# Retuning the first attention sweep: which ring slot ScalarE scores, and when TensorE transposes the first-layer rows

A Trainium2 kernel in raw Bass, reviewed for correctness before it was run.

## The reference

~~~python
import numpy as np
import jax
import jax.numpy as jnp
def _softmax(x, axis=-1):
    return jax.nn.softmax(x, axis=axis)
def _gelu(x):
    return jax.nn.gelu(x, approximate=True)
def _silu(x):
    return jax.nn.silu(x)
def _sigmoid(x):
    return jax.nn.sigmoid(x)
def _layernorm(x, axis=-1, eps=1e-05):
    m = jnp.mean(x, axis=axis, keepdims=True)
    v = jnp.var(x, axis=axis, keepdims=True)
    return (x - m) / jnp.sqrt(v + eps)
def _scatter_add(tgt, idx, src, axis=0):
    return tgt.at[idx].add(src)
def _segment_sum(src, seg, n):
    return jax.ops.segment_sum(src, seg, n)
kernel_name = 'mk_adj_resnorm_d2_adj_r2_3bf313'
def setup_inputs(seed: int=0):
    np.random.seed(seed)
    _w = jnp.asarray
    def _rec_inputs():
        import jax
        import jax.numpy as jnp
        _gk = jax.random.key(seed)
        x = -0.0005207 + 1.001 * jax.random.normal(jax.random.fold_in(_gk, 1), (4096, 128), jnp.float32)
        _w = (1.0 + jnp.arange(4096, dtype=jnp.float32)) ** (-0.5)
        _w = _w / _w.mean()
        _pij = jnp.clip(0.00390625 * _w[:, None] * _w[None, :], 0.0, 1.0)
        _a = jax.random.uniform(jax.random.fold_in(_gk, 2), (4096, 4096)) < _pij
        _af = _a.astype(jnp.float32)
        adj = _af
        return (x, adj)
    x, adj = _rec_inputs()
    def _L0_gnn_setup():
        import jax, jax.numpy as jnp
        import numpy as np
        N = 4096
        DIN = 128
        DOUT = 128
        EDGE_P = 0.004
        key = jax.random.key(seed)
        k1, k2, k3, k4, k5 = jax.random.split(key, 5)
        h = jax.random.normal(k1, (N, DIN), dtype=jnp.float32)
        adj = (jax.random.uniform(k2, (N, N)) < EDGE_P).astype(jnp.float32)
        xav_w = float(np.sqrt(6.0 / (DIN + DOUT)))
        weight = jax.random.uniform(k3, (DIN, DOUT), minval=-xav_w, maxval=xav_w, dtype=jnp.float32)
        xav_a = float(np.sqrt(6.0 / (DOUT + 1)))
        a_l = jax.random.uniform(k4, (DOUT,), minval=-xav_a, maxval=xav_a, dtype=jnp.float32)
        a_r = jax.random.uniform(k5, (DOUT,), minval=-xav_a, maxval=xav_a, dtype=jnp.float32)
        b = jnp.zeros((DOUT,), dtype=jnp.float32)
        return {'h': h, 'adj': adj, 'weight': weight, 'a_l': a_l, 'a_r': a_r, 'b': b}
    _L0_gnn_all = _L0_gnn_setup()
    _L0_gnn_in = {k: v for k, v in _L0_gnn_all.items() if k in ('weight', 'a_l', 'a_r', 'b')}
    del _L0_gnn_all
    def _L1_gnn_setup():
        import jax, jax.numpy as jnp
        import numpy as np
        N = 4096
        IN_F = 128
        OUT_F = 128
        ATTN_DIM = 2
        NEG_INF = -1e+18
        key = jax.random.key(seed)
        k1, k2, k3, k4, k5 = jax.random.split(key, 5)
        node_feats = jax.random.normal(k1, (N, IN_F), dtype=jnp.float32)
        Ahat = (jax.random.uniform(k2, (N, N)) < 0.01).astype(jnp.float32)
        Ahat = Ahat.at[jnp.arange(N), jnp.arange(N)].set(1.0)
        bound_w = 1.0 / np.sqrt(IN_F)
        bound_wa = 1.0 / np.sqrt(OUT_F)
        bound_a = 1.0 / np.sqrt(2 * ATTN_DIM)
        w = jax.random.uniform(k3, (IN_F, OUT_F), minval=-bound_w, maxval=bound_w, dtype=jnp.float32)
        w_a = jax.random.uniform(k4, (OUT_F, ATTN_DIM), minval=-bound_wa, maxval=bound_wa, dtype=jnp.float32)
        a = jax.random.uniform(k5, (2 * ATTN_DIM, 1), minval=-bound_a, maxval=bound_a, dtype=jnp.float32)
        return {'node_feats': node_feats, 'Ahat': Ahat, 'w': w, 'w_a': w_a, 'a': a}
    _L1_gnn_all = _L1_gnn_setup()
    _L1_gnn_in = {k: v for k, v in _L1_gnn_all.items() if k in ('w', 'w_a', 'a')}
    del _L1_gnn_all
    return {'x': x, 'adj': adj, 'L0_gnn_weight': _L0_gnn_in['weight'], 'L0_gnn_a_l': _L0_gnn_in['a_l'], 'L0_gnn_a_r': _L0_gnn_in['a_r'], 'L0_gnn_b': _L0_gnn_in['b'], 'L1_gnn_w': _L1_gnn_in['w'], 'L1_gnn_w_a': _L1_gnn_in['w_a'], 'L1_gnn_a': _L1_gnn_in['a']}
def reference(x, adj, L0_gnn_weight, L0_gnn_a_l, L0_gnn_a_r, L0_gnn_b, L1_gnn_w, L1_gnn_w_a, L1_gnn_a):
    import jax
    import jax.numpy as jnp
    def _L0_gnn_ref(h, adj, weight, a_l, a_r, b):
        import jax, jax.numpy as jnp
        import numpy as np
        N = 4096
        DIN = 128
        DOUT = 128
        EDGE_P = 0.004
        x = h @ weight
        el = x @ a_l
        er = x @ a_r
        mask = adj != 0
        scores = el[:, None] + er[None, :]
        attn = jnp.exp(jax.nn.leaky_relu(scores, negative_slope=0.2))
        attn = jnp.where(mask, attn, 0.0)
        denom = jnp.maximum(attn.sum(axis=-1, keepdims=True), 1e-12)
        A = attn / denom
        out = A @ x + b
        return out
    def _L1_gnn_ref(node_feats, Ahat, w, w_a, a):
        import jax, jax.numpy as jnp
        import numpy as np
        N = 4096
        IN_F = 128
        OUT_F = 128
        ATTN_DIM = 2
        NEG_INF = -1e+18
        h_prime = node_feats @ w
        h_reduced = h_prime @ w_a
        f_src = (h_reduced @ a[:ATTN_DIM]).squeeze(-1)
        f_dst = (h_reduced @ a[ATTN_DIM:]).squeeze(-1)
        e = f_src[:, None] + f_dst[None, :]
        masked_e = jnp.where(Ahat > 0, e, NEG_INF)
        attn_scores = jax.nn.softmax(masked_e, axis=-1)
        out = attn_scores @ h_prime
        return jax.nn.relu(out)
    x = _layernorm(x + _L0_gnn_ref(x, adj, L0_gnn_weight, L0_gnn_a_l, L0_gnn_a_r, L0_gnn_b), axis=-1)
    x = _layernorm(x + _L1_gnn_ref(x, adj, L1_gnn_w, L1_gnn_w_a, L1_gnn_a), axis=-1)
    return x
_drawn_inputs = setup_inputs
def setup_inputs(seed=0):
    import zlib
    import numpy as np
    out = dict(_drawn_inputs(seed))
    spreads = {'L0_gnn_b': (0.0, 0.1)}
    factors = {'L1_gnn_w_a': 4.115, 'L1_gnn_a': 8.0}
    for name, (base, spread) in spreads.items():
        noise = np.random.default_rng([zlib.crc32(name.encode()), seed]).standard_normal(out[name].shape)
        drawn = base * np.exp(spread * noise) if base else spread * noise
        out[name] = jnp.asarray(drawn.astype(out[name].dtype))
    for name, factor in factors.items():
        out[name] = (out[name] * factor).astype(out[name].dtype)
    return out
~~~

## The kernel before

This version passed the check below.

Parts that the change does not touch are left out, as marked.

~~~python
from contextlib import ExitStack
import numpy as np
import concourse.bass as bass
from concourse import mybir
ALU = mybir.AluOpType
ACT = mybir.ActivationFunctionType
F32 = mybir.dt.float32
F16 = mybir.dt.float16
BF16 = mybir.dt.bfloat16
I8 = mybir.dt.int8
I32 = mybir.dt.int32
AX = mybir.AxisListType
P = 128
N = 4096
D = 128
DA = D + 1
DV = D + 2
TILES = N // P
HALF = N // 2
HB = HALF // P
QB = HB // 2
RING = 4
STEP = 2 * RING
TURNS = TILES // RING
AHEAD = 2
BANK = 512
PER_BANK = BANK // DA
BANKS = -(-HB // PER_BANK)
SLOTS = BANKS * PER_BANK
H_GROUPS = -(-TILES // 3)
START = H_GROUPS + 1
GROUP = 4
GROUPS = TILES // GROUP
FIN = 4
A_GROUPS = GROUPS // 2
ACT_SLOT = 2
RESIDENT = TILES // 2
SWEEPS0 = 2
L1 = 2
SLOPE = 0.2
EPS = 1e-5
TINY = 1e-12
LOG2E = 1.4426950408889634
LN2_HI = 355.0 / 512.0
LN2_LO = -2.12194440e-4
EXPONENT = 1 << 23
EXP_MASK = 0x7F800000
V_SCALE = 13
W_WIDTHS = [D + 2, D, D, D, D, P, 2, P, 1]
W_AT = [sum(W_WIDTHS[:k]) for k in range(len(W_WIDTHS) + 1)]
W_COLS = W_AT[-1]
NEG_INF = -1e18
WARM_UP = 12
TE_LOW, TE_HIGH = 47.0, 187.0
class Chain:
    def __init__(self, eng, sem, call, per):
        self.eng, self.sem, self.call, self.per, self.k = eng, sem, call, per, 0
    def inc(self, ins):
        self.k += 1
        ins.then_inc(self.sem, 1)
    def wait(self):
        self.eng.wait_ge(self.sem, self.call * self.per + self.k)
    def step(self, ins):
        self.inc(ins)
        self.wait()
    def end(self):
        assert self.k == self.per, (self.k, self.per)
class Tile:
    def __init__(self, w, base, i=0, step=0):
        self.w, self.base = w, base
        self.fixed = step == 0
        self.jt = base + i * step
        self.n = w * TILES + self.jt
        self.slot = base % RING
        self.turn = w * TURNS + base // RING + i * (step // RING)
        self.resident = base % 2 == 1
        self.half = base // 2 + i * (step // 2)
        self.again_slot = base // 2 % RING
        self.again_turn = base // STEP + i * (step // STEP)
        self.first = self.fixed and base == 0
        self.last = self.fixed and base == TILES - 1
        self.at = (i, step)
    def ahead(self, k):
        if self.fixed and self.base + k >= TILES:
            return Tile(self.w + 1, self.base + k - TILES)
        return Tile(self.w, self.base + k, *self.at)
def turns(eng, w, lo, hi, tile, step=RING, before=None):
    with eng.Fori(0, (hi - lo) // step) as i:
        for u in range(step):
            if before and u % RING == 0:
                before(i * (step // RING) + u // RING)
            tile(Tile(w, lo + u, i, step))
def build(nc, adjT, adj, xT, x, weights_d, out):
    with ExitStack() as ctx:
        def sb(name, shape, dt=F32):
            return ctx.enter_context(nc.sbuf_tensor(name, shape, dt))
        def sem(name):
            return ctx.enter_context(nc.semaphore(name))
        signs = sb("signs", [P, RESIDENT, N], I8)
        adj_ring = sb("adj_ring", [P, RING, HALF])
        pair = sb("pair", [P, RING, HALF])
        pair16 = pair[:, :, :].bitcast(BF16)
        V = sb("V", [P, TILES * 2 * DV], F16)
        V_v = V[:, :].rearrange("p (t c) -> p t c", c=2 * DV)
        elb = [V[:, h * HB * 2 * DV:h * HB * 2 * DV + 2 * HALF].bitcast(F32) for h in range(2)]
        haug = sb("haug", [P, TILES, DA])
        obuf = haug[:, 0:HB, 0:D]
        fin = haug[:, HB:2 * HB, 0:D]
        xs = sb("xs", [P, TILES, D])
        read0 = sb("read0", [P, HB - BANKS // 2 * PER_BANK, D])
        xT_sb = signs[:, RESIDENT - 4:RESIDENT, :].rearrange("p t n -> p (t n)").bitcast(F32)
        weights = sb("weights", [P, W_COLS])
        w0, w0T, w1_sb, w1T_sb, bb, ident, alr, waT_f, adst_f = (
            weights[:, a:z] for a, z in zip(W_AT, W_AT[1:]))
        waT, adst = waT_f[0:2, :], adst_f[0:2, :]
        wad = sb("wad", [P, 1])
        wf = sb("wf", [P, 1])
        ones = sb("ones", [P, D])
        walb = sb("walb", [P, P])
        xmb = sb("xmb", [P, P])
        zeros = sb("zeros", [P, PER_BANK * DA], BF16)
        elr = sb("elr", [P, TILES, 2])
        Fj = sb("Fj", [P, TILES])
        fe = sb("fe", [P, 2, SLOTS])
        den = sb("den", [P, SLOTS])
        coef = sb("coef", [P, SLOTS])
        none = sb("none", [P, SLOTS])
        stats = sb("stats", [P, GROUP, 6])
        scratch = sb("scratch", [P, 2])
        mv = [sb(f"mv{k}", [P, GROUP, 2]) for k in range(2)]
        veps = [sb(f"veps{k}", [P, GROUP]) for k in range(2)]
        rstd = [sb(f"rstd{k}", [P, GROUP]) for k in range(2)]
        shift = [sb(f"shift{k}", [P, GROUP]) for k in range(2)]
        t_stats = sb("t_stats", [P, QB, 6])
        t_mv = sb("t_mv", [P, QB, 2])
        t_veps = sb("t_veps", [P, QB])
        t_rstd = sb("t_rstd", [P, QB])
        t_half_neg = sb("t_half_neg", [P, QB])
        half_neg = t_half_neg[:, 0:GROUP]
        x1n = sb("x1n", [P, GROUP, D])
        x1T = sb("x1T", [P, GROUP * P])
        xsum = sb("xsum", [P, GROUPS])
        xtot = sb("xtot", [P, 1])
        hmean = sb("hmean", [P, D])
        k_int = sb("k_int", [P, GROUP], I32)
        u1 = sb("u1", [P, GROUP])
        u2 = sb("u2", [P, GROUP])
        rj = sb("rj", [P, GROUP])
        hmax = sb("hmax", [P, GROUP])
        hmax1 = sb("hmax1", [P, GROUP])
        hexp = sb("hexp", [P, GROUP], I32)
        hinv = sb("hinv", [P, GROUP], I32)
        q = sb("q", [P, GROUP])
        kf = sb("kf", [P, TILES])
        hef = sb("hef", [P, TILES])
        te = sb("te", [P, TILES])
        tec = sb("tec", [P, TILES])
        pj = sb("pj", [P, TILES], I32)
        pj_f = pj[:, :].bitcast(F32)
        kpart = sb("kpart", [P, 1])
        k1 = sb("k1", [1, 1])
        Kb = sb("Kb", [P, 1])
        far = sb("far", [P, 2, TILES])
        far_any = sb("far_any", [P, 1])
        flag = sb("flag", [1, 1], I32)
        fb = V[:, 0:2 * N].bitcast(F32)
        hfull = haug[:, :, 0:D]
        adj_row = adj_ring[:, 0:2, :].rearrange("p a n -> p (a n)")
        e_row = pair[:, 0:2, :].rearrange("p a n -> p (a n)")
        t_row = pair[:, 2:4, :].rearrange("p a n -> p (a n)")
        wfb = sb("wfb", [P, P])
        g_max = sb("g_max", [P, 1])
        g_sum = sb("g_sum", [P, 1])
        g_rec = sb("g_rec", [P, 1])
        g_y = sb("g_y", [P, D])
        g_out = sb("g_out", [P, D])
        acc = ctx.enter_context(nc.psum_tensor("acc", [P, BANKS, BANK], F32))
        ps_t = ctx.enter_context(nc.psum_tensor("ps_t", [P, BANK], F32))
        ps_h = ctx.enter_context(nc.psum_tensor("ps_h", [P, BANK], F32))
        small = [ps_t, ps_h]
        def el_bank(c):
            return acc[:, c % BANKS, :]
        def acc_of(block, bank0=0):
            c = block % PER_BANK * DA
            return acc[:, bank0 + block // PER_BANK, c:c + DA]
        def den_of(bank0, lo, hi):
            return acc[:, bank0 + lo:bank0 + hi, 0:PER_BANK * DA].rearrange(
                "p k (s c) -> p k s c", c=DA)[:, :, :, D]
        def by_bank(t, lo, hi):
            return t[:, lo * PER_BANK:hi * PER_BANK].rearrange("p (k s) -> p k s", s=PER_BANK)
        w_in = sem("w_in")
        xT_in = [sem(f"xT_in{c}") for c in range(4)]
        x_in = sem("x_in")
        consts = sem("consts")
        wa_done = sem("wa_done")
        wa_copied = sem("wa_copied")
        el_done = sem("el_done")
        el_copied = sem("el_copied")
        h0_done = sem("h0_done")
        elr_copied = sem("elr_copied")
        F_done = sem("F_done")
        haug_done = sem("haug_done")
        fe_done = sem("fe_done")
        xb_done = sem("xb_done")
        adj_in = [sem(f"adj_in{s}") for s in range(RING)]
        again_in = [sem(f"again_in{s}") for s in range(RING)]
        scored_v = sem("scored_v")
        scored_a = sem("scored_a")
        exped = sem("exped")
        masked = sem("masked")
        scaled_v = sem("scaled_v")
        scaled_a = sem("scaled_a")
        tile_used = sem("tile_used")
        first_done = sem("first_done")
        coef_done = sem("coef_done")
        freed_v = sem("freed_v")
        freed_a = sem("freed_a")
        y0_added = sem("y0_added")
        own = {k: sem(f"own_{k}")
               for k in ("var", "pow", "parts", "mask", "coef", "stats", "tail", "mean", "k", "far")}
        var_done = sem("var_done")
        rstd_done = sem("rstd_done")
        norm_done = sem("norm_done")
        x1_kept = sem("x1_kept")
        t_done = sem("t_done")
        t_copied = sem("t_copied")
        h_done = sem("h_done")
        u_done = sem("u_done")
        r_done = sem("r_done")
        q_done = sem("q_done")
        hi_done = sem("hi_done")
        v_done = sem("v_done")
        k_part = sem("k_part")
        k_row = sem("k_row")
        k_one = sem("k_one")
        k_bcast = sem("k_bcast")
        p_done = sem("p_done")
        mean_in = sem("mean_in")
        mean_mm = sem("mean_mm")
        mean_done = sem("mean_done")
        x1_added = sem("x1_added")
        stats_done = sem("stats_done")
        y_done = sem("y_done")
        shift_done = sem("shift_done")
        means_done = sem("means_done")
        last_done = sem("last_done")
        stored = [sem(f"stored{s}") for s in range(FIN)]
        far_done = sem("far_done")
        far_sum = sem("far_sum")
        flag_done = sem("flag_done")
        g_w = sem("g_w")
        g_x = sem("g_x")
        g_t = sem("g_t")
        g_tc = sem("g_tc")
        g_f = sem("g_f")
        g_fc = sem("g_fc")
        g_h = sem("g_h")
        g_hc = sem("g_hc")
        g_adj = sem("g_adj")
        g_own = sem("g_own")
        g_e = sem("g_e")
        g_exp = sem("g_exp")
        g_turn = sem("g_turn")
        g_tcopy = sem("g_tcopy")
        g_acc = sem("g_acc")
        g_var = sem("g_var")
        g_pow = sem("g_pow")
        g_row = sem("g_row")
        g_stored = sem("g_stored")
        BLOCKS = [HB, HB, HB, QB, QB]
        COL0 = [0, HALF, 0, HALF, HALF + QB * P]
        BANK0 = [0, 0, 0, 0, BANKS // 2]
        NBANKS = [-(-n // PER_BANK) for n in BLOCKS]
        FIRST = [BANKS // 2, BANKS // 2, BANKS // 2, 1, NBANKS[-1]]
        DVE_BANKS = [[0, 1, 2], [0, 1, 2], [0, 2, 4], [0], range(NBANKS[-1])]
        ACT_BANKS = [[k for k in range(n) if k not in d] for n, d in zip(NBANKS, DVE_BANKS)]
        SHARE = len(DVE_BANKS[0]) * PER_BANK
        def read_before(banks, w, bank=None):
            return sum(len(banks[v]) for v in range(w)) + (banks[w].index(bank) + 1 if bank is not None else 0)
        def blocks_of(w, bank):
            return range(bank * PER_BANK, min((bank + 1) * PER_BANK, BLOCKS[w]))
        def obuf_row(w, n):
            return n + (QB if w == L1 + 2 else 0)
        def tiles_used(eng, t):
            if t.w or t.base >= RING:
                eng.wait_ge(tile_used, t.n - RING + 1)
        def slot_free1(eng, t):
            if t.w == L1 and t.base < RING:
                eng.wait_ge(masked, t.n - RING + 1)
            else:
                eng.wait_ge(tile_used, t.n - RING + 1)
        def adj_arrived(eng, t):
            eng.wait_ge(adj_in[t.slot], 16 * (t.turn + 1))
        def scores_by_act(t):
            return t.slot == ACT_SLOT
        def cols_of(w):
            return slice(COL0[w], COL0[w] + BLOCKS[w] * P)
        plan0 = {e: {} for e in ("pe", "act", "dve")}
        plan1 = {e: {} for e in ("pe", "act", "dve")}
        def at(plan, tile, stage, g):
            plan.setdefault(tile, []).append((stage, g))
        for k in range(A_GROUPS):
            b0 = 1 + 6 * k
            at(plan0["dve"], b0 + 1, "variance", k)
            at(plan0["pe"], b0 + 3, "turn", k)
            at(plan0["act"], b0 + 5, "copy_T", k)
            at(plan0["pe"], b0 + 4, "project", k)
            at(plan0["dve"], b0 + 6, "powers", k)
            at(plan0["act"], b0 + 8, "exp_r", k)
            at(plan0["dve"], b0 + 8, "parts", k)
            at(plan0["act"], b0 + 10, "high", k)
            at(plan0["dve"], b0 + 10, "low", k)
            b1, g = 6 * k, A_GROUPS + k
            at(plan1["dve"], b1, "variance", g)
            at(plan1["pe"], b1 + 3, "turn", g)
            at(plan1["act"], b1 + 6, "copy_T", g)
            at(plan1["pe"], b1 + 5, "project", g)
            at(plan1["dve"], b1 + 8, "powers", g)
            at(plan1["act"], b1 + 9, "exp_r", g)
            at(plan1["dve"], b1 + 10, "parts", g)
            at(plan1["act"], b1 + 10, "high", g)
            at(plan1["dve"], b1 + 11, "low", g)
        plan2 = {e: {} for e in ("act", "dve")}
        for k in range(3):
            b2 = 8 + 7 * k
            at(plan2["dve"], b2, "last_y", k)
            at(plan2["dve"], b2 + 2, "last_var", k)
            at(plan2["dve"], b2 + 4, "last_shift", k)
            at(plan2["act"], b2 + 7, "finish", k)
        for p in (plan0["dve"], plan1["dve"], plan2["dve"]):
            for tile in p:
                p[tile].sort(key=lambda s: s[1])
        def rows_out(g):
            return (out.rearrange("(t p) d -> p t d", p=P)[:, g * GROUP:(g + 1) * GROUP, :],
                    fin[:, g % FIN * GROUP:(g % FIN + 1) * GROUP, :])
        def last_rows(g):
            if g < HB // GROUP:
                return obuf[:, g * GROUP:(g + 1) * GROUP, :], g * GROUP
            g -= HB // GROUP
            return obuf[:, g * GROUP:(g + 1) * GROUP, :], g % (QB // GROUP) * GROUP
        block = ctx.enter_context(nc.Block())
        @block.sync
        def _(sp):
            def load_xT(c):
                sp.dma_start(xT_sb[:, c * 1024:(c + 1) * 1024],
                             xT[:, c * 1024:(c + 1) * 1024]).then_inc(xT_in[c], 16)
            def load(t):
                tiles_used(sp, t)
                sp.dma_start(adj_ring[:, t.slot, :],
                             adjT[t.w, bass.ds(t.jt, 1), :, :].rearrange("a p n -> p (a n)"))\
                  .then_inc(adj_in[t.slot], 16)
            sp.dma_start(weights[:, :], weights_d).then_inc(w_in, 16)
            load_xT(0)
            load_xT(1)
            load(Tile(0, 0))
            load_xT(2)
            load_xT(3)
            for jt in range(1, RING):
                load(Tile(0, jt))
            sp.dma_start(xs[:, :, :], x.rearrange("(t p) d -> p t d", p=P)).then_inc(x_in, 16)
            turns(sp, 0, RING, TILES, load)
            turns(sp, 1, 0, TILES, load)
            def load_again(t):
                if t.w == L1 and t.base < STEP:
                    sp.wait_ge(tile_used, L1 * TILES - RING + t.again_slot + 1)
                else:
                    sp.wait_ge(scaled_v, (t.w - L1) * RESIDENT + t.half - RING + 1)
                off = COL0[t.w] % HALF
                cols = BLOCKS[t.w] * P
                sp.dma_start(adj_ring[:, t.again_slot, 0:cols],
                             adjT[COL0[t.w] // HALF, bass.ds(t.jt, 1), :, off:off + cols]
                             .rearrange("a p n -> p (a n)")).then_inc(again_in[t.again_slot], 16)
            def even(t):
                if not t.resident:
                    load_again(t)
            for jt in range(STEP):
                even(Tile(L1, jt))
            turns(sp, L1, STEP, TILES, even, STEP)
            turns(sp, L1 + 1, 0, TILES, even, STEP)
            turns(sp, L1 + 2, 0, TILES, even, STEP)
            sp.wait_ge(last_done, 1)
            sp.dma_start(*rows_out(GROUPS - 2)).then_inc(stored[(GROUPS - 2) % FIN], 16)
            for s in range(FIN):
                sp.wait_ge(stored[s], 16 * (GROUPS // FIN))
            sp.wait_ge(flag_done, 2)
            far_nodes = sp.value_load(flag[0:1, 0:1], min_val=0, max_val=N)
            with sp.If(far_nodes > 0):
                with sp.Fori(0, TILES) as t:
                    sp.wait_ge(g_e, t * 3 + 2)
                    sp.dma_start(adj_row, adj.rearrange("(t p) n -> t p n", p=P)[bass.ds(t, 1), :, :]
                                 .rearrange("a p n -> p (a n)")).then_inc(g_adj, 16)
                    sp.wait_ge(g_row, t + 1)
                    sp.dma_start(out.rearrange("(t p) d -> t p d", p=P)[bass.ds(t, 1), :, :]
                                 .rearrange("a p d -> p (a d)"), g_out[:, :]).then_inc(g_stored, 16)
        @block.gpsimd
        def _(pool):
            pool.memset(ones[:, :], 1.0).then_inc(consts, 1)
            pool.memset(zeros[:, :], 0.0).then_inc(consts, 1)
            pool.memset(fe[:, :, :], 1.0).then_inc(consts, 1)
            pool.memset(t_half_neg[:, :], -0.5).then_inc(consts, 1)
            pool.wait_ge(x_in, 16)
            pool.wait_ge(w_in, 16)
            pool.tensor_tensor(xs[:, :, :], xs[:, :, :],
                               bb.unsqueeze(1).to_broadcast([P, TILES, D]), ALU.add).then_inc(xb_done, 1)
            pool.wait_ge(consts, 4)
            pool.wait_ge(xb_done, 1)
            def add_share(w):
                pool.wait_ge(freed_a, read_before(ACT_BANKS, w + 1))
                ys = xs[:, w * HB + SHARE:(w + 1) * HB, :]
                pool.tensor_tensor(ys, ys, read0[:, 0:HB - SHARE, :], ALU.add).then_inc(y0_added, 1)
            def rsqrt(c, k=0):
                c.step(pool.tensor_tensor(rstd[k][:, :], veps[k][:, :], half_neg[:, :], ALU.pow))
            def keep(g):
                pool.wait_ge(norm_done, g + 1)
                pool.tensor_copy(xs[:, g * GROUP:(g + 1) * GROUP, :], x1n[:, :, :]).then_inc(x1_kept, 1)
            for g in range(GROUPS):
                pool.wait_ge(var_done, g + 1)
                rsqrt(Chain(pool, rstd_done, g, 1))
                if g:
                    pool.wait_ge(t_done, g)
                    pool.wait_ge(x1_kept, g)
                for k in range(GROUP):
                    ins = pool.tensor_scalar(x1n[:, k, :], xs[:, g * GROUP + k, :], mv[0][:, k, 0:1],
                                             rstd[0][:, k:k + 1], ALU.subtract, ALU.mult)
                ins.then_inc(norm_done, 1)
                if g % A_GROUPS == 0:
                    add_share(g // A_GROUPS)
                keep(g)
            def add_x1(g):
                w = L1 + (g >= HB // GROUP)
                pool.wait_ge(freed_v, read_before(DVE_BANKS, w + 1))
                pool.wait_ge(freed_a, read_before(ACT_BANKS, w + 1))
                rows = last_rows(g)[0]
                pool.tensor_tensor(rows, rows, xs[:, g * GROUP:(g + 1) * GROUP, :], ALU.add)\
                    .then_inc(x1_added, 1)
            def last_rsqrt(g):
                pool.wait_ge(y_done, g + 1)
                rsqrt(Chain(pool, rstd_done, GROUPS + g, 1), g % 2)
            add_x1(0)
            for g in range(4):
                if g < 3:
                    add_x1(g + 1)
                last_rsqrt(g)
            add_x1(4)
            add_x1(5)
            for g in range(4, GROUPS - 2):
                last_rsqrt(g)
            pool.wait_ge(y_done, GROUPS - 1)
            c = Chain(pool, rstd_done, 2 * GROUPS - 2, 1)
            c.step(pool.tensor_tensor(t_rstd[:, :], t_veps[:, :], t_half_neg[:, :], ALU.pow))
            pool.wait_ge(flag_done, 2)
            far_nodes = pool.value_load(flag[0:1, 0:1], min_val=0, max_val=N)
            with pool.If(far_nodes > 0):
                with pool.Fori(0, TILES) as t:
                    pool.wait_ge(g_var, t + 1)
                    pool.tensor_tensor(rstd[0][:, :], veps[0][:, :], half_neg[:, :], ALU.pow).then_inc(g_pow, 1)
        @block.scalar
        def _(act):
            def copy_el(c):
                act.wait_ge(el_done, c + 1)
                act.activation(elb[c // 4][:, c % 4 * BANK:(c % 4 + 1) * BANK], el_bank(c), ACT.Copy)\
                   .then_inc(el_copied, 1)
            def exp_F(a):
                t0 = 3 * a
                n = min(3, TILES - t0)
                act.wait_ge(elr_copied, a + 1)
                act.activation(Fj[:, t0:t0 + n], elr[:, t0:t0 + n, 1], ACT.Exp, scale=SLOPE).then_inc(F_done, 1)
            def tile0(t):
                s = t.slot
                if scores_by_act(t):
                    if t.w or t.base >= RING:
                        act.wait_ge(masked, t.n - RING + 1)
                    act.activation(pair[:, s, :], elb[t.w], ACT.Relu, bias=elr[:, bass.ds(t.jt, 1), 1])\
                       .then_inc(scored_a, 1)
                    act.wait_ge(scored_a, t.turn + 1)
                else:
                    act.wait_ge(scored_v, t.turn * (RING - 1) + s - (s > ACT_SLOT) + 1)
                ins = act.activation(pair[:, s, :], pair[:, s, :], ACT.Exp, scale=1.0 - SLOPE)
                if t.resident:
                    adj_arrived(act, t)
                    ins = act.activation(signs[:, bass.ds(t.half, 1), COL0[t.w]:COL0[t.w] + HALF]
                                         .rearrange("p a n -> p (a n)"), adj_ring[:, s, :], ACT.Sign)
                ins.then_inc(exped, 1)
            def read_out(w, parts=(0, 1)):
                if w == 1:
                    act.wait_ge(y0_added, 1)
                if w > L1:
                    act.wait_ge(norm_done, GROUPS + (2 if w == L1 + 1 else 4))
                for bank in ACT_BANKS[w]:
                    if (bank >= FIRST[w]) not in parts:
                        continue
                    act.wait_ge(coef_done, 2 * w + 1 + (bank >= FIRST[w]))
                    for n in blocks_of(w, bank):
                        dst = read0[:, n - SHARE, :] if w < L1 else obuf[:, obuf_row(w, n), :]
                        ins = act.activation(dst, acc_of(n, BANK0[w])[:, 0:D],
                                             ACT.Relu if w >= L1 else ACT.Copy, scale=coef[:, n:n + 1])
                    ins.then_inc(freed_a, 1)
            def copy_T(g):
                act.wait_ge(t_done, g + 1)
                if g:
                    act.wait_ge(h_done, g)
                act.activation(x1T[:, :], ps_t[:, :], ACT.Identity,
                               accum_out=xsum[:, g:g + 1]).then_inc(t_copied, 1)
            def exp_r(g):
                act.wait_ge(u_done, g + 1)
# ... lines 506 to 538 left out
            for jt in range(TILES):
                if jt == 2:
                    read_out(0)
                for stage, g in plan0["act"].get(jt, []):
                    stages[stage](g)
                tile0(Tile(1, jt))
# ... lines 545 to 602 left out
        def _(dve):
# ... lines 604 to 786 left out
            for jt in range(TILES):
                if jt == 1:
                    read_out(0)
                for stage, g in plan0["dve"].get(jt, []):
                    stages[stage](g)
                if jt == 26:
# ... lines 793 to 953 left out
        def _(pe):
# ... lines 955 to 1001 left out
            def tile0(t):
# ... lines 1003 to 1012 left out
                ins.then_inc(tile_used, 1)
            def turn(g):
                pe.wait_ge(norm_done, g + 1)
                if g:
# ... lines 1017 to 1022 left out
            def project(g):
# ... lines 1024 to 1031 left out
                ins.then_inc(h_done, 1)
            stages = {"turn": turn, "project": project}
            for jt in range(START):
                pe.wait_ge(haug_done, jt // 3 + 1)
# ... lines 1036 to 1042 left out
            for jt in range(TILES):
                for stage, g in plan0["pe"].get(jt, []):
                    stages[stage](g)
                if jt == 28:
# ... lines 1047 to 1121 left out
def kernel(x, adj, L0_gnn_weight, L0_gnn_a_l, L0_gnn_a_r, L0_gnn_b, L1_gnn_w, L1_gnn_w_a, L1_gnn_a):
# ... lines 1123 to 1129 left out
    parts = [W, W.T, w, w.T, b, np.eye(P, dtype=np.float32), a_lr,
             np.asarray(L1_gnn_w_a).T, np.asarray(L1_gnn_a)[2:4]]
    for part, at in zip(parts, W_AT):
        weights[:part.shape[0], at:at + part.shape[1]] = part
    arrays = {
        "adjT": adj.T.reshape(TILES, P, 2, HALF).transpose(2, 0, 1, 3),
# ... lines 1136 to 1139 left out
    args = [nc.dram_tensor(k, v.shape, mybir.dt.from_np(v.dtype), kind="ExternalInput").ap()
            for k, v in arrays.items()]
    out = nc.dram_tensor("rows_out", (N, D), F32, kind="ExternalOutput").ap()
# ... lines 1143 to 1146 left out
~~~

## The change

The first layer's raw scores are shared between VectorE and ScalarE, with ScalarE computing the relu of `el + er` for one ring slot in four. This version gives ScalarE slot 0 instead of slot 2, so it also takes the opening tile of each half sweep. In the second half, TensorE's transposes of normalised row groups move one tile earlier, which leaves more time before `copy_T` and `project`. Only the schedule is meant to change.

~~~diff
--- before.py
+++ after.py
@@ -32,9 +32,9 @@
 GROUP = 4
 GROUPS = TILES // GROUP
 FIN = 4
 A_GROUPS = GROUPS // 2
-ACT_SLOT = 2
+ACT_SLOT = 0
 RESIDENT = TILES // 2
 SWEEPS0 = 2
 L1 = 2
 SLOPE = 0.2
@@ -301,9 +301,9 @@
             plan.setdefault(tile, []).append((stage, g))
         for k in range(A_GROUPS):
             b0 = 1 + 6 * k
             at(plan0["dve"], b0 + 1, "variance", k)
-            at(plan0["pe"], b0 + 3, "turn", k)
+            at(plan0["pe"], b0 + 2, "turn", k)
             at(plan0["act"], b0 + 5, "copy_T", k)
             at(plan0["pe"], b0 + 4, "project", k)
             at(plan0["dve"], b0 + 6, "powers", k)
             at(plan0["act"], b0 + 8, "exp_r", k)
~~~

## The check

The check is the build for the chip, then a run in the instruction-level simulator with its race detector on. The run must end, and the outputs must be finite and agree with the reference within bounds. The ways it can end:

A. it passes
B. a data race: two accesses to the same memory (SBUF, PSUM or DRAM) that nothing orders, a PSUM bank conflict among them
C. a semaphore race: a wait that different increments can meet, or an increment or clear that is not ordered with a wait and can change what the wait sees
D. deadlock or hang: instructions wait on each other for ever, whether the build finds the cycle, the simulator stops, or the run times out
E. NaN or inf turns up in an output or on the way
F. wrong values: finite, but they differ from the reference by more than the check allows
G. a read of memory that was never written or still holds another tile's data, or an access out of bounds
H. the build refuses the kernel: no space, an operand or instruction that the hardware rules do not allow, or a check of the builder such as low-precision accumulation
I. the chip stops the program with an error

## The review, before the run

**Counts after the slot change.** A VectorE-scored tile is awaited with `t.turn * (RING - 1) + s - (s > ACT_SLOT) + 1`. With `ACT_SLOT = 0`, slots 1, 2, 3 give 1, 2, 3 in turn 0 and 4, 5, 6 in turn 1. That is dense and matches three increments per turn. `scored_a` gets one increment per turn and is awaited at `t.turn + 1`. Both are right over both halves, provided that VectorE skips tiles through `scores_by_act`.

**`pair[0]` reuse.** ScalarE writes it at tile n after `masked >= n - 3`, so the mask of tile n-4 has read it. Tile (1,0) waits for 29, which is the mask of tile 28. The mask of n-4 needs an earlier `exped` and an earlier adjacency load, so there is no cycle. The handover to the second layer, `slot_free1`, waits for `masked >= 61` at tile 64, which covers slot 0.

**`V` overlay.** Groups 0 to 3 write `V` tiles 0 to 15 during w=1, over `elb[0]`. ScalarE's last read of `elb[0]` is now tile 28 instead of tile 30, so this is no tighter.

**Earlier `turn`.** It now runs at PE tiles 3, 9, 15 and 21.
- It waits for `norm_done >= k+1`. Pool needs `var_done` from VectorE at tiles 2, 8, 14 and 20, issued before TensorE can have finished those tiles.
- Pool's other waits, `t_done >= g` and `x1_kept >= g`, concern the previous group. For group 1 they follow `add_share(0)`, which needs ScalarE's `read_out(0)` at tile 2.
- `project` stays at 5+6k. Its `t_copied` comes from ScalarE ahead of tile 6+6k, which does not depend on a later PE tile.
- `copy_T(k-1)` reads `ps_t` at ScalarE tile 6k, and `project(k-1)` already depends on that copy. The stage order is unchanged. No deadlock or bank conflict found.

**The opening tile deserves the least trust.** ScalarE now runs `act.activation(pair[:, s, :], elb[t.w], ACT.Relu, bias=elr[...])` at tile (0,0). The guard `if t.w or t.base >= RING` is false there, so `tile0` itself waits for nothing before that read.

- `elb[0]` is written by ScalarE's own four `copy_el` calls, which increment `el_copied`. Issue order on one engine does not make a read after a write safe. The kernel acts on this: `act.wait_ge(scored_a, t.turn + 1)` stands between its own Relu and Exp.
- With slot 2, ScalarE first waited for `scored_v >= 1` at tile 0. VectorE must have seen the `elb` copies before that score, so the order came through VectorE. With slot 0 that path is gone for the first read.
- `elr[:, 0, 1]` was covered by the same path. It is now covered only if `exp_F(0)`, with `act.wait_ge(elr_copied, a + 1)`, comes before tile 0.
- `exp_F(0)` alone would not clearly cover all four `elb` copies. `elr_copied` comes from the projection, and an `el` bank is reused only at c=6 and c=7, which would order about the first two copies.

An explicit `act.wait_ge(el_copied, 4)` in the omitted ScalarE start-up would close this. The slot-2 version did not need one, and the shown helpers contain none. Later ScalarE tiles look safe: tile 4 waits for `masked >= 1`, and (1,0) is ordered through `masked` and the adjacency loads.

VectorE carries a smaller form of this risk if its `el_copied` wait sits inside the scoring of tile 0 and it now skips that scoring.

**Numerics.** Both engines compute the same fp32 add and relu. Shapes and space do not change.

If the start-up has no wait, the likely report is an unordered write and read of `elb[0]`. An unwritten `elr` column would instead show as a never-written read.

Chances: A 0.41, B 0.45, C 0.01, D 0.04, E 0.02, F 0.02, G 0.04, H 0.01, I 0.00

Forecast: B

## The result

The version failed with a data race.

~~~text
RaceCondition: Single-core race (core 0)
READ(V) without proper synchronization with prior op WRITE(V) which is Activation instruction #1, but this READ is only synchronized with Activation instructions through #0.
Prior Instruction I-548 : ACT Activation wait:S[el_done]>=1 out=[dt.float32@V_set:[[4160, 128], [1, 512]]] in=[dt.float32@acc_set:[[3072, 128], [1, 512]], 0, 1, 0] func=ActivationFunctionType.Copy  update:S[el_copied]++1
Current Instruction I-557 : ACT Activation out=[dt.float32@pair_set:[[8192, 128], [1, 2048]]] in=[dt.float32@V_set:[[4160, 128], [1, 2048]], dt.float32@elr_set+1:[[64, 128], [2, 1]], 1, 0] func=ActivationFunctionType.Relu  update:S[scored_a]++1
~~~

## The repair

A later version passed the same check. Against the failing version:

~~~diff
--- before.py
+++ after.py
@@ -27,19 +27,19 @@
 PER_BANK = BANK // DA
 BANKS = -(-HB // PER_BANK)
 SLOTS = BANKS * PER_BANK
 H_GROUPS = -(-TILES // 3)
 START = H_GROUPS + 1
 GROUP = 4
 GROUPS = TILES // GROUP
 FIN = 4
 A_GROUPS = GROUPS // 2
-ACT_SLOT = 0
+ACT_SLOT = 2
 RESIDENT = TILES // 2
 SWEEPS0 = 2
 L1 = 2
 SLOPE = 0.2
 EPS = 1e-5
 TINY = 1e-12
 LOG2E = 1.4426950408889634
 LN2_HI = 355.0 / 512.0
 LN2_LO = -2.12194440e-4
~~~

## Why

**The fault.** The cause is `ACT_SLOT = 0`. It makes `scores_by_act` true for the opening tile, so ScalarE reads `elb[0]` there before its waits have ordered all of its own earlier writes to it.

**Decoding the message.**
- The prior instruction waits for `S[el_done]>=1` and updates `el_copied`. `copy_el(c)` waits for `c + 1`, so this is c = 0. It writes 512 columns at the start of `V`, which is `elb[0][:, 0:512]`.
- The current instruction is a Relu into `pair` at offset 0, which is slot 0. It reads 2048 fp32 columns from the start of `V`, which is `elb[0]` and so w = 0.
- Its bias is `elr_set+1`, which is `elr[:, 0, 1]` and so `jt` = 0. This is Tile(0, 0).

**The order of events.**
1. ScalarE issues `copy_el(0)`, which increments `el_copied`.
2. ScalarE reaches Tile(0, 0). The guard `if t.w or t.base >= RING` is 0 or (0 >= 4), so no `masked` wait is made. The Relu carries no wait in the message.
3. The Relu reads columns that copy 0 wrote. The tool numbers that copy Activation instruction #1 and finds the Relu ordered only through #0.

Program order on one engine does not count as ordering here. The kernel follows the same rule: `act.wait_ge(scored_a, t.turn + 1)` stands between the Relu and the Exp on the same tile.

**Why slot 2 worked.** With `ACT_SLOT = 2`, Tile(0, 0) takes the other branch and waits for `scored_v` at 0 * 3 + 0 - 0 + 1 = 1. Tile(0, 1) waits for 2. Only then does the Relu of Tile(0, 2) read `elb[0]`. VectorE's first score has to read `elb[0]` too, and its wait for the copies lies in lines left out. The earlier version passed, so the order was carried, most likely by that route (copies, `el_copied`, VectorE, `scored_v`, ScalarE). No printed wait of ScalarE's names `el_copied`.

**The repair.** Its one changed line, `ACT_SLOT = 2`, restores this chain of real semaphore waits, so it cures the race rather than silencing the check. It does so by going back: ScalarE no longer takes the opening tile. The dependence on VectorE's first score remains unwritten in the code.

The other edit, `at(plan0["pe"], b0 + 2, "turn", k)`, is not in the repair diff, so it stayed. The version that kept it passed, so the earlier transposes have nothing to do with the failure.

A repair that keeps slot 0 would add, among other things, `act.wait_ge(el_copied, 4)` before Tile(0, 0), because copies c = 0 to 3 fill `elb[0]`. Not run.

**What is not settled.**
- The run stopped at its first report. It does not show whether the `elr` operand, or the read of `elb[1]` at Tile(1, 0), was ordered with slot 0, so that one wait may not have been enough.
- Where ScalarE issues `copy_el(4)` to `copy_el(7)` and `exp_F(0)` relative to Tile(0, 0) is left out.
- Whether any Activation instruction counts as #0 is not shown.

## On a chip

The hazard is real in kind: the Trainium skill's page "VectorE: DVE Perf Modes" measures stale same-engine reads on VectorE, and a stale ScalarE accumulator output used as the next `scale`, when no semaphore stands between. Whether this Relu would read stale columns is not shown: the page reports that one intervening VectorE op removed the effect, and other copies may stand between copy 0 and this read. A chip run could therefore come out right by timing alone, with nothing in the code to guarantee it.

## The review in hindsight

The forecast and the place were right. The deciding step was to evaluate the guard for the first tile: `if t.w or t.base >= RING` is false at (0,0), so "`tile0` itself waits for nothing before that read". Next came the question of what had ordered that read with slot 2, and the answer was `scored_v >= 1`, reached through VectorE. The kernel's own Relu-to-Exp wait showed that issue order was not enough.

One step was not borne out. The review said that an `el` bank is reused at c=6 and c=7, "which would order about the first two copies". That assumed that TensorE waits for copies 0 and 1 before it reuses their banks, that the projection behind `elr_copied` comes after that, and that `exp_F(0)` precedes Tile(0, 0) on ScalarE. The tool reports the very first copy, c = 0, as unordered, so no such order was in force at the read. Those lines are left out, so which assumption failed is not shown.

The statement that (1,0) is safe was not tested, because the run stopped before it could be. Clearing the `turn` move was right: the repaired version kept it and passed.

## What to carry to other kernels

When work moves to another engine or to an earlier tile, list every operand of the first instruction in its new place and find the wait that orders each one. A dependency may have been carried by a wait meant for something else, here a score from another engine. Pay particular attention to first-trip guards that skip waits, and to data that the same engine wrote earlier: off TensorE, program order on one engine does not replace a semaphore or an explicit drain.
